# A change to a kernel

A Trainium2 kernel in Tile for eight cores. Each change is traced through the code before it is run; then its result is given, and at the end why.

## The inputs

From the reference program:

~~~python
kernel_name = 'mk_xattn_ffn_d1_seqx_r2_d04bd8'
~~~

The reference program's inputs, by name, type and shape, before any split over the cores:

~~~text
x: bfloat16 [4, 2048, 512]
ctx_768: bfloat16 [4, 77, 384]
L0_xattn_Wq: bfloat16 [512, 512]
L0_xattn_bq: bfloat16 [512]
L0_xattn_Wk: bfloat16 [384, 512]
L0_xattn_bk: bfloat16 [512]
L0_xattn_Wv: bfloat16 [384, 512]
L0_xattn_bv: bfloat16 [512]
L0_xattn_Wo: bfloat16 [512, 512]
L0_xattn_bo: bfloat16 [512]
L0_ffn_expert_embeddings: bfloat16 [8, 512]
L0_ffn_first_linear: bfloat16 [8, 1024, 512]
L0_ffn_second_linear: bfloat16 [8, 512, 1024]
~~~

## The kernel

This version passes the check below.

~~~python
import concourse.bass as bass
from concourse import mybir
from concourse.libnrt import CoreAddress, get_dma_mask_from_physical, logical_to_physical_core_id
BF = mybir.dt.bfloat16
F32 = mybir.dt.float32
I32 = mybir.dt.int32
A = mybir.AluOpType
AF = mybir.ActivationFunctionType
AX = mybir.AxisListType
G8 = [list(range(8))]
NT = 8
CAP = 160
Q = CAP // 16
SK = 77
BIG = 1.0e6
EPS = 1e-5
def input_shard_spec():
    return {}
def kernel(tc, ins, outs):
    nc = tc.nc
    V, S, P, T = nc.vector, nc.scalar, nc.gpsimd, nc.tensor
    x = ins["x"][:, :, :].rearrange("b s d -> (b s) d")
    out = outs[0][:, :, :].rearrange("b s d -> (b s) d")
    xv = x.rearrange("(c p r) d -> r p c d", p=128, r=8)
    ov = out.rearrange("(c p r) d -> c p r d", p=128, r=8)
    pid = nc.partition_id()
    sb = nc.dram_tensor("h_send", [8 * CAP, 512], BF, kind="Internal")
    yb = nc.dram_tensor("y_recv", [8 * CAP, 512], BF, kind="Internal")
    keep = tc.alloc_tile_pool(name="keep", bufs=1)
    attn = tc.alloc_tile_pool(name="attn", bufs=1)
    work = tc.alloc_tile_pool(name="work", bufs=2)
    xt = keep.tile([128, NT, 512], BF, name="xt")
    ctx = attn.tile([128, 3, 384], BF, name="ctx")
    ctxf = ins["ctx_768"][:, :, :].rearrange("b s d -> (b s) d")
    brow = attn.tile([16, 128], BF, name="brow")
    borow = attn.tile([1, 512], BF, name="borow")
    wk = attn.tile([128, 3, 512], BF, name="wk")
    wv = attn.tile([128, 3, 512], BF, name="wv")
    wq = attn.tile([128, 4, 512], BF, name="wq")
    wo = attn.tile([128, 4, 512], BF, name="wo")
    emb = attn.tile([8, 512], BF, name="emb")
    w1r = attn.tile([128, 8, 512], BF, name="w1r")
    w2r = attn.tile([128, 4, 1024], BF, name="w2r")
    for b in range(3):
        n = min(128, 308 - b * 128)
        nc.sync.dma_start(out=ctx[0:n, b, :], in_=ctxf[b * 128 : b * 128 + n, :])
    nc.sync.dma_start(out=wk[:], in_=ins["L0_xattn_Wk"][:, :].rearrange("(k p) d -> p k d", p=128))
    nc.sync.dma_start(out=xt[:, 0:2, :], in_=xv[bass.ds(pid, 1), :, 0:2, :].rearrange("o p c d -> (o p) c d"))
    nc.sync.dma_start(out=wq[:], in_=ins["L0_xattn_Wq"][:, :].rearrange("(k p) d -> p k d", p=128))
    for i, nm in enumerate(["bq", "bk", "bv", "bo"]):
        nc.scalar.dma_start(out=brow[4 * i : 4 * i + 4, :], in_=ins["L0_xattn_" + nm][:].rearrange("(g p) -> g p", p=128))
    nc.scalar.dma_start(out=borow[:], in_=ins["L0_xattn_bo"][:].rearrange("(o d) -> o d", o=1))
    nc.scalar.dma_start(out=emb[:], in_=ins["L0_ffn_expert_embeddings"][:, :])
    nc.sync.dma_start(out=wv[:], in_=ins["L0_xattn_Wv"][:, :].rearrange("(k p) d -> p k d", p=128))
    nc.sync.dma_start(out=wo[:], in_=ins["L0_xattn_Wo"][:, :].rearrange("(k p) d -> p k d", p=128))
    for b in range(1, 4):
        nc.sync.dma_start(
            out=xt[:, 2 * b : 2 * b + 2, :], in_=xv[bass.ds(pid, 1), :, 2 * b : 2 * b + 2, :].rearrange("o p c d -> (o p) c d")
        )
    nc.sync.dma_start(
        out=w1r[:], in_=ins["L0_ffn_first_linear"][bass.ds(pid, 1), :, :].rearrange("o (t p) h -> p (o t) h", p=128)
    )
    nc.sync.dma_start(
        out=w2r[:], in_=ins["L0_ffn_second_linear"][bass.ds(pid, 1), :, :].rearrange("o (t p) i -> p (o t) i", p=128)
    )
    ident = keep.tile([128, 128], BF, name="ident")
    V.memset(ident[:], 0.0)
    P.affine_select(out=ident[:], in_=ident[:], pattern=[[-1, 128]], compare_op=A.not_equal, fill=1.0, base=0, channel_multiplier=1)
    lst = keep.tile([128, 128], BF, name="lst")
    V.memset(lst[:], 1.0)
    P.affine_select(out=lst[:], in_=lst[:], pattern=[[1, 128]], compare_op=A.is_gt, fill=0.0, base=0, channel_multiplier=-1)
    ones = keep.tile([128, 128], BF, name="ones")
    V.memset(ones[:], 1.0)
    band = keep.tile([128, 16], F32, name="band")
    V.memset(band[:], 0.0)
    P.affine_select(out=band[:], in_=band[:], pattern=[[1, 16]], compare_op=A.not_equal, fill=1.0, base=-8, channel_multiplier=0)
    ohp = keep.tile([128, 8], F32, name="ohp")
    V.tensor_copy(out=ohp[:], in_=band[:, bass.ds(8 - pid, 8)])
    ecap_i = keep.tile([128, 8], I32, name="ecap_i")
    P.iota(ecap_i[:], pattern=[[CAP, 8]], base=0, channel_multiplier=0)
    ecap = keep.tile([128, 8], F32, name="ecap")
    V.tensor_copy(out=ecap[:], in_=ecap_i[:])
    ind = keep.tile([128, 3, 4], BF, name="ind")
    V.memset(ind[:], 1.0)
    P.affine_select(out=ind[:], in_=ind[:], pattern=[[128, 3], [-96, 4]], compare_op=A.is_ge, fill=0.0, base=0, channel_multiplier=1)
    P.affine_select(out=ind[:], in_=ind[:], pattern=[[-128, 3], [96, 4]], compare_op=A.is_ge, fill=0.0, base=SK - 1, channel_multiplier=-1)
    zt = keep.tile([128, Q, 512], BF, name="zt")
    P.memset(zt[:], 0.0)
    nc.scalar.dma_start(out=sb[:, :].rearrange("(p q) d -> p q d", p=128), in_=zt[:])
    yt = keep.tile([128, NT, 2, 512], BF, name="yt")
    P.memset(yt[:], 0.0)
    KB = attn.tile([128, 4, 4, 384], BF, name="KB")
    V.memset(KB[:], 0.0)
    VB = attn.tile([128, 4, 3, 4, 132], BF, name="VB")
    V.memset(VB[:], 0.0)
    psA = tc.alloc_tile_pool(name="psA", bufs=1, space=bass.MemoryType.PSUM)
    def pt():
        return psA.tile([128, 4, 128], BF, name="t", tag="t", bufs=1)
    def pm():
        return psA.tile([128, 512], F32, name="m", tag="m", bufs=2)
    def pr():
        return psA.tile([128, 2, 8], F32, name="r", tag="r", bufs=1)
    bcol = attn.tile([128, 16], F32, name="bcol")
    t = pt()
    T.transpose(t[:, 0, 0:16], brow[:], ident[0:16, 0:16])
    V.tensor_copy(out=bcol[:], in_=t[:, 0, 0:16])
    ET = attn.tile([128, 4, 8], BF, name="ET")
    t = pt()
    for k in range(4):
        T.transpose(t[:, k, 0:8], emb[:, k * 128 : (k + 1) * 128], ident[0:8, 0:8])
    V.tensor_copy(out=ET[:], in_=t[:, :, 0:8])
    ctxT = attn.tile([128, 3, 384], BF, name="ctxT")
    for b in range(3):
        n = min(128, 308 - b * 128)
        t = pt()
        for k in range(3):
            T.transpose(t[:, k, 0:n], ctx[0:n, b, k * 128 : (k + 1) * 128], ident[0:n, 0:n])
        S.copy(out=ctxT[:, :, b * 128 : b * 128 + n], in_=t[:, 0:3, 0:n])
    for g in range(4):
        m = pm()
        for k in range(3):
            T.matmul(m[:, 0:308], lhsT=wk[:, k, g * 128 : (g + 1) * 128], rhs=ctxT[:, k, 0:308], start=k == 0, stop=k == 2)
        for h in range(4):
            r = slice(32 * h, 32 * h + 32)
            V.tensor_scalar(
                out=KB[r, :, g, 96 * h : 96 * h + SK],
                in0=m[r, 0:308].rearrange("p (b s) -> p b s", b=4),
                scalar1=bcol[r, 4 + g : 5 + g],
                scalar2=None,
                op0=A.add,
            )
    for j in range(3):
        for b in range(4):
            V.tensor_copy(out=VB[:, b, j, :, 128:132], in_=ind[:, j : j + 1, :].to_broadcast([128, 4, 4]))
    VSEG = [(0, 0, 77, 0, 0), (1, 0, 32, 0, 96), (1, 32, 64, 1, 0), (1, 64, 77, 1, 32), (2, 0, 64, 1, 64), (2, 64, 77, 2, 0), (3, 0, 32, 2, 32), (3, 32, 64, 2, 64), (3, 64, 77, 2, 96)]
    def build_v(b):
        m = pm()
        for k in range(3):
            T.matmul(m[0:SK, :], lhsT=ctxT[:, k, b * SK : (b + 1) * SK], rhs=wv[:, k, :], start=k == 0, stop=k == 2)
        mv4 = m[:, :].rearrange("p (g h d) -> p g h d", g=4, h=4)
        for i, (h, k0, k1, j, p0) in enumerate(VSEG):
            o = VB[p0 : p0 + k1 - k0, b, j, :, 32 * h : 32 * h + 32]
            S.copy(out=o, in_=mv4[k0:k1, :, h, :])
    build_v(0)
    woT = attn.tile([128, 4, 512], BF, name="woT")
    for k in range(4):
        t = pt()
        for d in range(4):
            T.transpose(t[:, d, :], wo[:, k, d * 128 : (d + 1) * 128], ident[:])
        S.copy(out=woT[:, :, k * 128 : (k + 1) * 128], in_=t[:])
    woE = attn.tile([128, 2, 4, 8], BF, name="woE")
    m = pm()
    for k in range(4):
        for d in range(4):
            T.matmul(m[:, k * 8 : k * 8 + 8], lhsT=woT[:, d, k * 128 : (k + 1) * 128], rhs=ET[:, d, :], start=d == 0, stop=d == 3)
    mE = m[:, 0:32].rearrange("p (k e) -> p k e", k=4)
    V.tensor_copy(out=woE[:, 0], in_=mE)
    V.tensor_tensor(out=woE[:, 1], in0=mE, in1=woE[:, 0], op=A.subtract)
    bvb = attn.tile([128, 8, 128], BF, name="bvb")
    V.tensor_copy(out=bvb[:], in_=bcol[:, 8:16].unsqueeze(2).to_broadcast([128, 8, 128]))
    bob = attn.tile([128, 512], F32, name="bob")
    m = pm()
    for k in range(4):
        T.matmul(m[:], lhsT=bvb[:, k, :], rhs=wo[:, k, :], start=k == 0, stop=False)
    T.matmul(m[:], lhsT=ones[0:1, :], rhs=borow[:], start=False, stop=True)
    V.tensor_copy(out=bob[:], in_=m[:])
    ebs = attn.tile([128, 2, 8], F32, name="ebs")
    m = pm()
    for k in range(4):
        T.matmul(m[:, 0:8], lhsT=bvb[:, k, :], rhs=woE[:, 0, k, :], start=k == 0, stop=False)
        T.matmul(m[:, 0:8], lhsT=bvb[:, k, :], rhs=woE[:, 1, k, :], start=False, stop=False)
        T.matmul(m[:, 0:8], lhsT=bvb[:, 4 + k, :], rhs=ET[:, k, :], start=False, stop=k == 3)
    V.tensor_copy(out=ebs[:, 0, :], in_=m[:, 0:8])
    m = pm()
    for k in range(4):
        T.matmul(m[:, 0:8], lhsT=ones[:], rhs=ET[:, k, :], start=k == 0, stop=k == 3)
    V.tensor_scalar(out=ebs[:, 1, :], in0=m[:, 0:8], scalar1=-1.0, scalar2=None, op0=A.mult)
    mk = keep.tile([128, NT, 8], BF, name="mk")
    oh1 = keep.tile([128, NT, 8], F32, name="oh1")
    oh2 = keep.tile([128, NT, 8], F32, name="oh2")
    tb = keep.tile([128, NT, 8], F32, name="tb")
    wts = keep.tile([128, NT, 2], F32, name="wts")
    idxi = keep.tile([128, NT, 2], I32, name="idxi")
    x1 = keep.tile([128, NT, 512], F32, name="x1")
    cum = keep.tile([128, NT, 8], BF, name="cum")
    V.memset(cum[:, 0, :], 0.0)
    epst = keep.tile([128, 1], F32, name="epst")
    V.memset(epst[:], EPS)
    def rsqrt(o, m):
        ln = work.tile([128, 2], F32, name="ln", tag="ln")
        S.activation(out=ln[:], in_=m[:, :, 1], func=AF.Ln, bias=epst[:])
        S.activation(out=o[:], in_=ln[:], func=AF.Exp, scale=-0.5)
    def bc(ap, n=8):
        return ap.unsqueeze(2).to_broadcast([128, 2, n])
    def be(ap):
        return ap.unsqueeze(1).to_broadcast([128, 2, 8])
    for b in range(4):
        if b:
            build_v(b)
        cs = slice(2 * b, 2 * b + 2)
        xT = work.tile([128, 4, 256], BF, name="xT")
        xnT = work.tile([128, 4, 256], BF, name="xnT")
        st = work.tile([128, 2, 6], F32, name="st")
        mv = work.tile([128, 2, 2], F32, name="mv")
        rstd = work.tile([128, 2], F32, name="rstd")
        xn = work.tile([128, 2, 512], BF, name="xn")
        xb = work.tile([128, 2, 512], F32, name="xb")
        for i in range(2):
            c = 2 * b + i
            V.bn_stats(out=st[:, i, :], in_=xt[:, c, :])
            V.bn_aggr(out=mv[:, i, :], in_=st[:, i, :])
        rsqrt(rstd, mv)
        for i in range(2):
            c = 2 * b + i
            t = pt()
            for k in range(4):
                T.transpose(t[:, k, :], xt[:, c, k * 128 : (k + 1) * 128], ident[:])
            S.copy(out=xT[:, :, i * 128 : (i + 1) * 128], in_=t[:])
            V.tensor_scalar(out=xn[:, i, :], in0=xt[:, c, :], scalar1=mv[:, i, 0:1], scalar2=rstd[:, i : i + 1], op0=A.subtract, op1=A.mult)
            t = pt()
            for k in range(4):
                T.transpose(t[:, k, :], xn[:, i, k * 128 : (k + 1) * 128], ident[:])
            V.tensor_copy(out=xnT[:, :, i * 128 : (i + 1) * 128], in_=t[:])
            P.tensor_tensor(out=xb[:, i, :], in0=xt[:, c, :], in1=bob[:], op=A.add)
        qT = work.tile([128, 4, 256], BF, name="qT")
        for gp in range(2):
            m = pm()
            for gg in range(2):
                g = 2 * gp + gg
                for k in range(4):
                    T.matmul(m[:, gg * 256 : gg * 256 + 256], lhsT=wq[:, k, g * 128 : (g + 1) * 128], rhs=xnT[:, k, :], start=k == 0, stop=k == 3)
            for gg in range(2):
                g = 2 * gp + gg
                S.activation(out=qT[:, g, :], in_=m[:, gg * 256 : gg * 256 + 256], func=AF.Identity, bias=bcol[:, g : g + 1])
        PT = work.tile([128, 12, 256], BF, name="PT")
        for s2 in range(6):
            s = psA.tile([128, 2, 256], F32, name="s", tag="s", bufs=2)
            for u in range(2):
                g, j = divmod(2 * s2 + u, 3)
                T.matmul(s[:, u, :], lhsT=KB[:, b, g, j * 128 : (j + 1) * 128], rhs=qT[:, g, :], start=True, stop=True)
            S.activation(out=PT[:, 2 * s2 : 2 * s2 + 2, :], in_=s[:], func=AF.Exp, scale=32 ** -0.5)
        L = pr()
        st2 = work.tile([128, 2, 6], F32, name="st2")
        mv2 = work.tile([128, 2, 2], F32, name="mv2")
        rstd2 = work.tile([128, 2], F32, name="rstd2")
        for i in range(2):
            c = 2 * b + i
            o = psA.tile([128, 2, 512], F32, name="o", tag="o", bufs=1)
            for g in range(4):
                oo = o[:, g // 2, (g % 2) * 132 : (g % 2) * 132 + 132]
                for j in range(3):
                    T.matmul(oo, lhsT=PT[:, 3 * g + j, i * 128 : (i + 1) * 128], rhs=VB[:, b, j, g, :], start=j == 0, stop=j == 2)
            rs = work.tile([128, 4, 4], F32, name="rs")
            on = work.tile([128, 512], BF, name="on")
            for gp in range(2):
                ov4 = o[:, gp, 0:264].rearrange("p (g w) -> p g w", g=2)
                V.reciprocal(out=rs[:, 2 * gp : 2 * gp + 2, :], in_=ov4[:, :, 128:132])
                V.tensor_tensor(
                    out=on[:, gp * 256 : gp * 256 + 256].rearrange("p (g h d) -> p g h d", g=2, h=4),
                    in0=ov4[:, :, 0:128].rearrange("p g (h d) -> p g h d", h=4),
                    in1=rs[:, 2 * gp : 2 * gp + 2, :].unsqueeze(3).to_broadcast([128, 2, 4, 32]),
                    op=A.mult,
                )
            t = pt()
            for k in range(4):
                T.transpose(t[:, k, :], on[:, k * 128 : (k + 1) * 128], ident[:])
            oT = work.tile([128, 4, 128], BF, name="oT")
            S.copy(out=oT[:], in_=t[:])
            m = pm()
            for k in range(4):
                T.matmul(m[:], lhsT=oT[:, k, :], rhs=wo[:, k, :], start=k == 0, stop=k == 3)
            for k in range(4):
                T.matmul(L[:, i, :], lhsT=xT[:, k, i * 128 : (i + 1) * 128], rhs=ET[:, k, :], start=k == 0, stop=False)
                T.matmul(L[:, i, :], lhsT=oT[:, k, :], rhs=woE[:, 0, k, :], start=False, stop=False)
                T.matmul(L[:, i, :], lhsT=oT[:, k, :], rhs=woE[:, 1, k, :], start=False, stop=k == 3)
            V.tensor_tensor(out=x1[:, c, :], in0=m[:], in1=xb[:, i, :], op=A.add)
            V.bn_stats(out=st2[:, i, :], in_=x1[:, c, :])
            V.bn_aggr(out=mv2[:, i, :], in_=st2[:, i, :])
        rsqrt(rstd2, mv2)
        hh = work.tile([128, 2, 512], BF, name="hh")
        for i in range(2):
            c = 2 * b + i
            V.tensor_scalar(out=hh[:, i, :], in0=x1[:, c, :], scalar1=mv2[:, i, 0:1], scalar2=rstd2[:, i : i + 1], op0=A.subtract, op1=A.mult)
        d = work.tile([128, 2, 8], F32, name="d")
        d2 = work.tile([128, 2, 8], F32, name="d2")
        mx = work.tile([128, 2, 4], F32, name="mx")
        V.tensor_tensor(out=d[:], in0=L[:], in1=be(ebs[:, 0, :]), op=A.add)
        V.tensor_tensor(out=d2[:], in0=be(ebs[:, 1, :]), in1=bc(mv2[:, :, 0]), op=A.mult)
        V.tensor_tensor(out=d[:], in0=d[:], in1=d2[:], op=A.add)
        V.tensor_tensor(out=d[:], in0=d[:], in1=bc(rstd2[:]), op=A.mult)
        V.tensor_reduce(out=mx[:, :, 0], in_=d[:], axis=AX.X, op=A.max)
        V.tensor_tensor(out=oh1[:, cs, :], in0=d[:], in1=bc(mx[:, :, 0]), op=A.is_equal)
        V.scalar_tensor_tensor(out=d2[:], in0=oh1[:, cs, :], scalar=-1e30, in1=d[:], op0=A.mult, op1=A.add)
        V.tensor_reduce(out=mx[:, :, 1], in_=d2[:], axis=AX.X, op=A.max)
        V.tensor_tensor(out=oh2[:, cs, :], in0=d2[:], in1=bc(mx[:, :, 1]), op=A.is_equal)
        V.tensor_tensor(out=mx[:, :, 2], in0=mx[:, :, 1], in1=mx[:, :, 0], op=A.subtract)
        ex = work.tile([128, 2], F32, name="ex")
        S.activation(out=ex[:], in_=mx[:, :, 2], func=AF.Exp)
        V.tensor_scalar(out=mx[:, :, 3], in0=ex[:], scalar1=1.0, scalar2=None, op0=A.add)
        V.reciprocal(out=wts[:, cs, 0], in_=mx[:, :, 3])
        V.tensor_tensor(out=wts[:, cs, 1], in0=ex[:], in1=wts[:, cs, 0], op=A.mult)
        v2 = work.tile([128, 2], F32, name="v2")
        V.tensor_scalar(out=v2[:], in0=wts[:, cs, 1], scalar1=0.0, scalar2=None, op0=A.is_gt)
        V.tensor_tensor(out=oh2[:, cs, :], in0=oh2[:, cs, :], in1=bc(v2[:]), op=A.mult)
        V.tensor_tensor(out=mk[:, cs, :], in0=oh1[:, cs, :], in1=oh2[:, cs, :], op=A.add)
        for i in range(2):
            c = 2 * b + i
            if c + 1 < NT:
                V.tensor_tensor(out=cum[:, c + 1, :], in0=cum[:, c, :], in1=mk[:, c, :], op=A.add)
        pos = pr()
        for i in range(2):
            c = 2 * b + i
            T.matmul(pos[:, i, :], lhsT=lst[:], rhs=mk[:, c, :], start=True, stop=False)
            T.matmul(pos[:, i, :], lhsT=ones[:], rhs=cum[:, c, :], start=False, stop=True)
        V.tensor_scalar(out=d2[:], in0=pos[:], scalar1=float(CAP), scalar2=BIG, op0=A.is_ge, op1=A.mult)
        V.tensor_tensor(out=tb[:, cs, :], in0=pos[:], in1=be(ecap[:]), op=A.add)
        V.tensor_tensor(out=tb[:, cs, :], in0=tb[:, cs, :], in1=d2[:], op=A.add)
        idf = work.tile([128, 2, 2], F32, name="idf")
        V.tensor_tensor(out=d[:], in0=oh1[:, cs, :], in1=tb[:, cs, :], op=A.mult)
        V.tensor_reduce(out=idf[:, :, 0], in_=d[:], axis=AX.X, op=A.add)
        V.tensor_tensor(out=d[:], in0=oh2[:, cs, :], in1=tb[:, cs, :], op=A.mult)
        V.tensor_reduce(out=idf[:, :, 1], in_=d[:], axis=AX.X, op=A.add)
        V.tensor_scalar(out=v2[:], in0=v2[:], scalar1=-BIG, scalar2=BIG, op0=A.mult, op1=A.add)
        V.tensor_tensor(out=idf[:, :, 1], in0=idf[:, :, 1], in1=v2[:], op=A.add)
        V.tensor_copy(out=idxi[:, cs, :], in_=idf[:])
        for i in range(2):
            c = 2 * b + i
            for k in range(2):
                P.indirect_dma_start(
                    out=sb[:, :],
                    out_offset=bass.IndirectOffsetOnAxis(ap=idxi[:, c, k : k + 1], axis=0),
                    in_=hh[:, i, :],
                    in_offset=None,
                    bounds_check=8 * CAP - 1,
                    oob_is_err=False,
                )
    w1T = keep.tile([128, 4, 1024], BF, name="w1T")
    w2T = keep.tile([128, 8, 512], BF, name="w2T")
    for it in range(8):
        t = pt()
        for k in range(4):
            T.transpose(t[:, k, :], w1r[:, it, k * 128 : (k + 1) * 128], ident[:])
        (V.tensor_copy if it % 2 else S.copy)(out=w1T[:, :, it * 128 : (it + 1) * 128], in_=t[:])
    for ht in range(4):
        for ip in range(2):
            t = pt()
            for k in range(4):
                T.transpose(t[:, k, :], w2r[:, ht, (4 * ip + k) * 128 : (4 * ip + k + 1) * 128], ident[:])
            (V.tensor_copy if ip else S.copy)(out=w2T[:, 4 * ip : 4 * ip + 4, ht * 128 : (ht + 1) * 128], in_=t[:])
    mg = keep.tile([128, 8, 64], BF, name="mg")
    rvh = keep.tile([128, Q, 512], BF, name="rvh")
    with tc.collective(replica_groups=G8, shared_outs=[mg[:], rvh[:]], sems=2) as cc:
        inc = cc.remote_dma_broadcast_einops(
            mg[:], mk[:].rearrange("p c e -> p (c e)"), remote_sem=cc.sems[0], repeat="R p f -> S p R f"
        )
        inc2 = cc.remote_dma_broadcast_einops(
            rvh[:], sb[:, :], remote_sem=cc.sems[1], rearrange="R (S q a) d -> S (R a) q d", sizes={"S": 8, "q": Q, "a": 16}
        )
        cc.wait_inc(cc.sems[0], inc, acquire=[mg[:]])
        cc.wait_inc(cc.sems[1], inc2, acquire=[rvh[:]])
    psA.release()
    work.release()
    attn.release()
    ffn = tc.alloc_tile_pool(name="ffn", bufs=1)
    psB = tc.alloc_tile_pool(name="psB", bufs=1, space=bass.MemoryType.PSUM)
    hsT = ffn.tile([128, 4, Q * 128], BF, name="hsT")
    ysb = ffn.tile([128, Q, 512], BF, name="ysb")
    for q in range(Q):
        t = psB.tile([128, 4, 128], BF, name="t2", tag="t2", bufs=2)
        for k in range(4):
            T.transpose(t[:, k, :], rvh[:, q, k * 128 : (k + 1) * 128], ident[:])
        (V.tensor_copy if q % 2 else S.copy)(out=hsT[:, :, q * 128 : (q + 1) * 128], in_=t[:])
    for q0 in range(0, Q, 4):
        nq = min(4, Q - q0)
        it = ffn.tile([128, 8, 512], BF, name="it", tag="it", bufs=2)
        for mi in range(8):
            m = psB.tile([128, 512], F32, name="m1", tag="m1", bufs=3)
            for k in range(4):
                T.matmul(m[:, 0 : nq * 128], lhsT=w1T[:, k, mi * 128 : (mi + 1) * 128], rhs=hsT[:, k, q0 * 128 : (q0 + nq) * 128], start=k == 0, stop=k == 3)
            if mi % 2:
                V.tensor_scalar(out=it[:, mi, 0 : nq * 128], in0=m[:, 0 : nq * 128], scalar1=0.0, scalar2=None, op0=A.max)
            else:
                S.activation(out=it[:, mi, 0 : nq * 128], in_=m[:, 0 : nq * 128], func=AF.Relu)
        for q in range(q0, q0 + nq):
            m = psB.tile([128, 512], F32, name="m2", tag="m2", bufs=3)
            for mi in range(8):
                T.matmul(m[:], lhsT=it[:, mi, (q - q0) * 128 : (q - q0 + 1) * 128], rhs=w2T[:, mi, :], start=mi == 0, stop=mi == 7)
            (V.tensor_copy if q % 2 else S.copy)(out=ysb[:, q, :], in_=m[:])
    e_r = ffn.tile([128, 9, 64], F32, name="e_r")
    V.memset(e_r[:, 0, :], 0.0)
    for r in range(8):
        V.tensor_tensor(out=e_r[:, r + 1, :], in0=e_r[:, r, :], in1=mg[:, r, :], op=A.add)
    sbf = ffn.tile([128, 64], BF, name="sbf")
    V.tensor_copy(out=sbf[:], in_=e_r[:, 8, :])
    crun = ffn.tile([128, NT, 8], BF, name="crun")
    V.memset(crun[:, 0, :], 0.0)
    for c in range(NT - 1):
        V.tensor_tensor(out=crun[:, c + 1, :], in0=crun[:, c, :], in1=sbf[:, c * 8 : c * 8 + 8], op=A.add)
    gp_ = psB.tile([128, 512], F32, name="m2", tag="m2", bufs=3)
    T.matmul(gp_[:, 0:64], lhsT=lst[:], rhs=sbf[:], start=True, stop=False)
    T.matmul(gp_[:, 0:64], lhsT=ones[:], rhs=crun[:].rearrange("p c e -> p (c e)"), start=False, stop=True)
    V.tensor_tensor(out=e_r[:, 0:8, :], in0=e_r[:, 0:8, :], in1=gp_[:, 0:64].unsqueeze(1).to_broadcast([128, 8, 64]), op=A.add)
    kp = ffn.tile([128, 8, 64], BF, name="kp")
    V.scalar_tensor_tensor(out=kp[:], in0=e_r[:, 0:8, :], scalar=1024.0, in1=mg[:], op0=A.is_lt, op1=A.mult)
    kt = psB.tile([128, 512], F32, name="m2", tag="m2", bufs=3)
    T.matmul(kt[:], lhsT=ones[:], rhs=kp[:].rearrange("p r f -> p (r f)"), start=True, stop=True)
    kre = ffn.tile([128, 8, 8], F32, name="kre")
    V.tensor_reduce(out=kre[:], in_=kt[:].rearrange("p (r c e) -> p r e c", r=8, c=8), axis=AX.X, op=A.add)
    ksel = ffn.tile([128, 8, 8], F32, name="ksel")
    lim = ffn.tile([128, 8], F32, name="lim")
    V.tensor_tensor(out=ksel[:], in0=kre[:], in1=ohp[:].unsqueeze(2).to_broadcast([128, 8, 8]), op=A.mult)
    V.tensor_reduce(out=lim[:], in_=ksel[:].rearrange("p r e -> p e r"), axis=AX.X, op=A.add)
    V.tensor_tensor(out=lim[:], in0=lim[:], in1=ecap[:], op=A.add)
    cmp = ffn.tile([128, NT, 8], F32, name="cmp")
    kw = ffn.tile([128, NT, 2], F32, name="kw")
    cm2 = ffn.tile([128, NT, 8], F32, name="cm2")
    V.tensor_tensor(out=cmp[:], in0=tb[:], in1=lim[:].unsqueeze(1).to_broadcast([128, NT, 8]), op=A.is_lt)
    V.tensor_tensor(out=cm2[:], in0=cmp[:], in1=oh1[:], op=A.mult)
    V.tensor_reduce(out=kw[:, :, 0], in_=cm2[:], axis=AX.X, op=A.add)
    V.tensor_tensor(out=cm2[:], in0=cmp[:], in1=oh2[:], op=A.mult)
    V.tensor_reduce(out=kw[:, :, 1], in_=cm2[:], axis=AX.X, op=A.add)
    V.tensor_tensor(out=kw[:], in0=kw[:], in1=wts[:], op=A.mult)
    with tc.collective(replica_groups=G8, shared_outs=[yb[:, :]], sems=1) as cc:
        inc = cc.remote_dma_broadcast_einops(
            yb[:, :], ysb[:], remote_sem=cc.sems[0], rearrange="R (S a) q d -> S (R q a) d", sizes={"S": 8, "q": Q, "a": 16}
        )
        cc.wait_inc(cc.sems[0], inc, acquire=[yb[:, :]])
    z = ffn.tile([128, NT, 512], BF, name="z")
    ob = ffn.tile([128, NT, 7, 512], BF, name="ob")
    for c in range(NT):
        for k in range(2):
            P.indirect_dma_start(
                out=yt[:, c, k, :],
                out_offset=None,
                in_=yb[:, :],
                in_offset=bass.IndirectOffsetOnAxis(ap=idxi[:, c, k : k + 1], axis=0),
                bounds_check=8 * CAP - 1,
                oob_is_err=False,
            )
        f = ffn.tile([128, 512], F32, name="f", tag="f", bufs=2)
        V.scalar_tensor_tensor(out=f[:], in0=yt[:, c, 0, :], scalar=kw[:, c, 0:1], in1=x1[:, c, :], op0=A.mult, op1=A.add)
        V.scalar_tensor_tensor(out=z[:, c, :], in0=yt[:, c, 1, :], scalar=kw[:, c, 1:2], in1=f[:], op0=A.mult, op1=A.add)
    with tc.collective(replica_groups=G8, shared_outs=[ob[:]], sems=8) as cc:
        for arm in tc.SwitchCoreId([mybir.EngineType.Pool]):
            r = arm.logical % 8
            base = arm.logical - r
            tgt = logical_to_physical_core_id(base, arm.node_id_4)
            tp = CoreAddress.from_physical(tgt)
            if r:
                mask = get_dma_mask_from_physical(arm.pa.phys, tgt)
                for c in range(NT):
                    cc.remote_dma(ob[:, c, r - 1, :], z[:, c, :], remote_sem=cc.sems[c], pid=tp.pnc, routing_id=tp.rid, dma_engine_mask=mask)
            else:
                cc.wait_entry_barrier(synchronizes=[])
                n = sum(
                    bin(get_dma_mask_from_physical(logical_to_physical_core_id(base + s, arm.node_id_4), tgt)).count("1")
                    for s in range(1, 8)
                )
                for c in range(NT):
                    cc.wait_inc(cc.sems[c], n, acquire=[ob[:, c]])
    for c in range(NT):
        nc.scalar.dma_start(out=ov[c][:, 0, :], in_=z[:, c, :], cond=(pid == 0))
        nc.sync.dma_start(out=ov[c][:, 1:8, :], in_=ob[:, c], cond=(pid == 0))
    psB.release()
    ffn.release()
    keep.release()
~~~

## The check

Each version is built for the chip and then run in the instruction-level simulator with its race detector on. The run must end, and the outputs must be finite and agree with the reference within bounds. A version can fail by a data race, a semaphore race, a deadlock, NaN or inf, wrong values, a read of memory that it has not written, or a refusal by the build. The simulator fills memory that was never written with NaN and refuses most reads of bytes that still belong to an earlier tile. Tile gives a tile its slot at its first write; tiles of one tag take their slots in the order in which the code first writes them, while other ready work may be reordered; a deadlock over slots is found when the kernel is built. The race detector takes semaphore waits and drains, with what follows from them, as order. Queue order serves between TensorE's matmuls and transposes, except in the row-tile case below; on another engine it does not order a compute instruction's write after an earlier compute instruction's read, whatever the distance. It also counts as data races, when nothing orders them, two engines on one PSUM bank and 32-partition quadrant, reads included; two matmuls from different row tiles of one tiling mode into one bank and quadrant; and two Pool instructions in which different Q7 cores both read or both write the same 16 partitions, the cores being counted from each operand's start partition. A wait on an engine's compute instruction covers its earlier compute instructions. Most reads of SBUF or PSUM bytes last written under another tensor's name are refused, padding included.

## Change 1, to the kernel above

~~~diff
--- before.py
+++ after.py
@@ -29,6 +29,7 @@
     keep = tc.alloc_tile_pool(name="keep", bufs=1)
     attn = tc.alloc_tile_pool(name="attn", bufs=1)
     work = tc.alloc_tile_pool(name="work", bufs=2)
+    S.preload_act_table_set("natural_log_exp_and_others")
     xt = keep.tile([128, NT, 512], BF, name="xt")
     ctx = attn.tile([128, 3, 384], BF, name="ctx")
     ctxf = ins["ctx_768"][:, :, :].rearrange("b s d -> (b s) d")
@@ -95,11 +96,10 @@
     V.memset(VB[:], 0.0)
     psA = tc.alloc_tile_pool(name="psA", bufs=1, space=bass.MemoryType.PSUM)
     def pt():
-        return psA.tile([128, 4, 128], BF, name="t", tag="t", bufs=1)
+        return psA.tile([128, 4, 256], BF, name="t", tag="t", bufs=2)
     def pm():
-        return psA.tile([128, 512], F32, name="m", tag="m", bufs=2)
-    def pr():
-        return psA.tile([128, 2, 8], F32, name="r", tag="r", bufs=1)
+        return psA.tile([128, 512], F32, name="m", tag="m", bufs=3)
+    rl = psA.tile([128, 2, NT, 8], F32, name="rl")
     bcol = attn.tile([128, 16], F32, name="bcol")
     t = pt()
     T.transpose(t[:, 0, 0:16], brow[:], ident[0:16, 0:16])
@@ -137,17 +137,19 @@
         m = pm()
         for k in range(3):
             T.matmul(m[0:SK, :], lhsT=ctxT[:, k, b * SK : (b + 1) * SK], rhs=wv[:, k, :], start=k == 0, stop=k == 2)
-        mv4 = m[:, :].rearrange("p (g h d) -> p g h d", g=4, h=4)
+        vs = work.tile([SK, 512], BF, name="vs", tag="vs")
+        S.copy(out=vs[:], in_=m[0:SK, :])
+        mv4 = vs[:].rearrange("p (g h d) -> p g h d", g=4, h=4)
         for i, (h, k0, k1, j, p0) in enumerate(VSEG):
             o = VB[p0 : p0 + k1 - k0, b, j, :, 32 * h : 32 * h + 32]
-            S.copy(out=o, in_=mv4[k0:k1, :, h, :])
+            P.tensor_copy(out=o, in_=mv4[k0:k1, :, h, :])
     build_v(0)
     woT = attn.tile([128, 4, 512], BF, name="woT")
     for k in range(4):
         t = pt()
         for d in range(4):
-            T.transpose(t[:, d, :], wo[:, k, d * 128 : (d + 1) * 128], ident[:])
-        S.copy(out=woT[:, :, k * 128 : (k + 1) * 128], in_=t[:])
+            T.transpose(t[:, d, 0:128], wo[:, k, d * 128 : (d + 1) * 128], ident[:])
+        S.copy(out=woT[:, :, k * 128 : (k + 1) * 128], in_=t[:, :, 0:128])
     woE = attn.tile([128, 2, 4, 8], BF, name="woE")
     m = pm()
     for k in range(4):
@@ -210,18 +212,19 @@
             V.bn_stats(out=st[:, i, :], in_=xt[:, c, :])
             V.bn_aggr(out=mv[:, i, :], in_=st[:, i, :])
         rsqrt(rstd, mv)
-        for i in range(2):
-            c = 2 * b + i
-            t = pt()
-            for k in range(4):
-                T.transpose(t[:, k, :], xt[:, c, k * 128 : (k + 1) * 128], ident[:])
-            S.copy(out=xT[:, :, i * 128 : (i + 1) * 128], in_=t[:])
+        t = pt()
+        for i in range(2):
+            for k in range(4):
+                T.transpose(t[:, k, i * 128 : (i + 1) * 128], xt[:, 2 * b + i, k * 128 : (k + 1) * 128], ident[:])
+        S.copy(out=xT[:], in_=t[:])
+        t = pt()
+        for i in range(2):
+            c = 2 * b + i
             V.tensor_scalar(out=xn[:, i, :], in0=xt[:, c, :], scalar1=mv[:, i, 0:1], scalar2=rstd[:, i : i + 1], op0=A.subtract, op1=A.mult)
-            t = pt()
-            for k in range(4):
-                T.transpose(t[:, k, :], xn[:, i, k * 128 : (k + 1) * 128], ident[:])
-            V.tensor_copy(out=xnT[:, :, i * 128 : (i + 1) * 128], in_=t[:])
+            for k in range(4):
+                T.transpose(t[:, k, i * 128 : (i + 1) * 128], xn[:, i, k * 128 : (k + 1) * 128], ident[:])
             P.tensor_tensor(out=xb[:, i, :], in0=xt[:, c, :], in1=bob[:], op=A.add)
+        V.tensor_copy(out=xnT[:], in_=t[:])
         qT = work.tile([128, 4, 256], BF, name="qT")
         for gp in range(2):
             m = pm()
@@ -234,57 +237,61 @@
                 S.activation(out=qT[:, g, :], in_=m[:, gg * 256 : gg * 256 + 256], func=AF.Identity, bias=bcol[:, g : g + 1])
         PT = work.tile([128, 12, 256], BF, name="PT")
         for s2 in range(6):
-            s = psA.tile([128, 2, 256], F32, name="s", tag="s", bufs=2)
+            s = pm()[:].rearrange("p (u f) -> p u f", u=2)
             for u in range(2):
                 g, j = divmod(2 * s2 + u, 3)
                 T.matmul(s[:, u, :], lhsT=KB[:, b, g, j * 128 : (j + 1) * 128], rhs=qT[:, g, :], start=True, stop=True)
-            S.activation(out=PT[:, 2 * s2 : 2 * s2 + 2, :], in_=s[:], func=AF.Exp, scale=32 ** -0.5)
-        L = pr()
+            S.activation(out=PT[:, 2 * s2 : 2 * s2 + 2, :], in_=s, func=AF.Exp, scale=32 ** -0.5)
+        L = rl[:, 0, cs, :]
         st2 = work.tile([128, 2, 6], F32, name="st2")
         mv2 = work.tile([128, 2, 2], F32, name="mv2")
         rstd2 = work.tile([128, 2], F32, name="rstd2")
-        for i in range(2):
-            c = 2 * b + i
-            o = psA.tile([128, 2, 512], F32, name="o", tag="o", bufs=1)
-            for g in range(4):
-                oo = o[:, g // 2, (g % 2) * 132 : (g % 2) * 132 + 132]
-                for j in range(3):
-                    T.matmul(oo, lhsT=PT[:, 3 * g + j, i * 128 : (i + 1) * 128], rhs=VB[:, b, j, g, :], start=j == 0, stop=j == 2)
+        to = pt()
+        for i in range(2):
+            c = 2 * b + i
             rs = work.tile([128, 4, 4], F32, name="rs")
             on = work.tile([128, 512], BF, name="on")
             for gp in range(2):
-                ov4 = o[:, gp, 0:264].rearrange("p (g w) -> p g w", g=2)
-                V.reciprocal(out=rs[:, 2 * gp : 2 * gp + 2, :], in_=ov4[:, :, 128:132])
+                o = psA.tile([128, 2, 132], F32, name="o", tag="o", bufs=2)
+                for gg in range(2):
+                    g = 2 * gp + gg
+                    for j in range(3):
+                        T.matmul(o[:, gg, :], lhsT=PT[:, 3 * g + j, i * 128 : (i + 1) * 128], rhs=VB[:, b, j, g, :], start=j == 0, stop=j == 2)
+                V.reciprocal(out=rs[:, 2 * gp : 2 * gp + 2, :], in_=o[:, :, 128:132])
                 V.tensor_tensor(
                     out=on[:, gp * 256 : gp * 256 + 256].rearrange("p (g h d) -> p g h d", g=2, h=4),
-                    in0=ov4[:, :, 0:128].rearrange("p g (h d) -> p g h d", h=4),
+                    in0=o[:, :, 0:128].rearrange("p g (h d) -> p g h d", h=4),
                     in1=rs[:, 2 * gp : 2 * gp + 2, :].unsqueeze(3).to_broadcast([128, 2, 4, 32]),
                     op=A.mult,
                 )
-            t = pt()
-            for k in range(4):
-                T.transpose(t[:, k, :], on[:, k * 128 : (k + 1) * 128], ident[:])
-            oT = work.tile([128, 4, 128], BF, name="oT")
-            S.copy(out=oT[:], in_=t[:])
+            for k in range(4):
+                T.transpose(to[:, k, i * 128 : (i + 1) * 128], on[:, k * 128 : (k + 1) * 128], ident[:])
+        oT = work.tile([128, 4, 256], BF, name="oT")
+        S.copy(out=oT[:], in_=to[:])
+        for i in range(2):
+            c = 2 * b + i
+            ts = slice(i * 128, (i + 1) * 128)
             m = pm()
             for k in range(4):
-                T.matmul(m[:], lhsT=oT[:, k, :], rhs=wo[:, k, :], start=k == 0, stop=k == 3)
-            for k in range(4):
-                T.matmul(L[:, i, :], lhsT=xT[:, k, i * 128 : (i + 1) * 128], rhs=ET[:, k, :], start=k == 0, stop=False)
-                T.matmul(L[:, i, :], lhsT=oT[:, k, :], rhs=woE[:, 0, k, :], start=False, stop=False)
-                T.matmul(L[:, i, :], lhsT=oT[:, k, :], rhs=woE[:, 1, k, :], start=False, stop=k == 3)
+                T.matmul(m[:], lhsT=oT[:, k, ts], rhs=wo[:, k, :], start=k == 0, stop=k == 3)
+            for k in range(4):
+                T.matmul(L[:, i, :], lhsT=xT[:, k, ts], rhs=ET[:, k, :], start=k == 0, stop=False)
+                T.matmul(L[:, i, :], lhsT=oT[:, k, ts], rhs=woE[:, 0, k, :], start=False, stop=False)
+                T.matmul(L[:, i, :], lhsT=oT[:, k, ts], rhs=woE[:, 1, k, :], start=False, stop=k == 3)
             V.tensor_tensor(out=x1[:, c, :], in0=m[:], in1=xb[:, i, :], op=A.add)
             V.bn_stats(out=st2[:, i, :], in_=x1[:, c, :])
             V.bn_aggr(out=mv2[:, i, :], in_=st2[:, i, :])
         rsqrt(rstd2, mv2)
         hh = work.tile([128, 2, 512], BF, name="hh")
-        for i in range(2):
-            c = 2 * b + i
-            V.tensor_scalar(out=hh[:, i, :], in0=x1[:, c, :], scalar1=mv2[:, i, 0:1], scalar2=rstd2[:, i : i + 1], op0=A.subtract, op1=A.mult)
+        nmr = work.tile([128, 2], F32, name="nmr")
+        V.scalar_tensor_tensor(out=nmr[:], in0=mv2[:, :, 0], scalar=-1.0, in1=rstd2[:], op0=A.mult, op1=A.mult)
+        for i in range(2):
+            c = 2 * b + i
+            S.activation(out=hh[:, i, :], in_=x1[:, c, :], func=AF.Identity, scale=rstd2[:, i : i + 1], bias=nmr[:, i : i + 1])
         d = work.tile([128, 2, 8], F32, name="d")
         d2 = work.tile([128, 2, 8], F32, name="d2")
         mx = work.tile([128, 2, 4], F32, name="mx")
-        V.tensor_tensor(out=d[:], in0=L[:], in1=be(ebs[:, 0, :]), op=A.add)
+        V.tensor_tensor(out=d[:], in0=L, in1=be(ebs[:, 0, :]), op=A.add)
         V.tensor_tensor(out=d2[:], in0=be(ebs[:, 1, :]), in1=bc(mv2[:, :, 0]), op=A.mult)
         V.tensor_tensor(out=d[:], in0=d[:], in1=d2[:], op=A.add)
         V.tensor_tensor(out=d[:], in0=d[:], in1=bc(rstd2[:]), op=A.mult)
@@ -307,13 +314,13 @@
             c = 2 * b + i
             if c + 1 < NT:
                 V.tensor_tensor(out=cum[:, c + 1, :], in0=cum[:, c, :], in1=mk[:, c, :], op=A.add)
-        pos = pr()
+        pos = rl[:, 1, cs, :]
         for i in range(2):
             c = 2 * b + i
             T.matmul(pos[:, i, :], lhsT=lst[:], rhs=mk[:, c, :], start=True, stop=False)
             T.matmul(pos[:, i, :], lhsT=ones[:], rhs=cum[:, c, :], start=False, stop=True)
-        V.tensor_scalar(out=d2[:], in0=pos[:], scalar1=float(CAP), scalar2=BIG, op0=A.is_ge, op1=A.mult)
-        V.tensor_tensor(out=tb[:, cs, :], in0=pos[:], in1=be(ecap[:]), op=A.add)
+        V.tensor_scalar(out=d2[:], in0=pos, scalar1=float(CAP), scalar2=BIG, op0=A.is_ge, op1=A.mult)
+        V.tensor_tensor(out=tb[:, cs, :], in0=pos, in1=be(ecap[:]), op=A.add)
         V.tensor_tensor(out=tb[:, cs, :], in0=tb[:, cs, :], in1=d2[:], op=A.add)
         idf = work.tile([128, 2, 2], F32, name="idf")
         V.tensor_tensor(out=d[:], in0=oh1[:, cs, :], in1=tb[:, cs, :], op=A.mult)
@@ -336,17 +343,19 @@
                 )
     w1T = keep.tile([128, 4, 1024], BF, name="w1T")
     w2T = keep.tile([128, 8, 512], BF, name="w2T")
-    for it in range(8):
+    for it in range(4):
         t = pt()
-        for k in range(4):
-            T.transpose(t[:, k, :], w1r[:, it, k * 128 : (k + 1) * 128], ident[:])
-        (V.tensor_copy if it % 2 else S.copy)(out=w1T[:, :, it * 128 : (it + 1) * 128], in_=t[:])
-    for ht in range(4):
+        for u in range(2):
+            for k in range(4):
+                T.transpose(t[:, k, u * 128 : (u + 1) * 128], w1r[:, 2 * it + u, k * 128 : (k + 1) * 128], ident[:])
+        (V.tensor_copy if it % 2 else S.copy)(out=w1T[:, :, it * 256 : (it + 1) * 256], in_=t[:])
+    for hp in range(2):
         for ip in range(2):
             t = pt()
-            for k in range(4):
-                T.transpose(t[:, k, :], w2r[:, ht, (4 * ip + k) * 128 : (4 * ip + k + 1) * 128], ident[:])
-            (V.tensor_copy if ip else S.copy)(out=w2T[:, 4 * ip : 4 * ip + 4, ht * 128 : (ht + 1) * 128], in_=t[:])
+            for u in range(2):
+                for k in range(4):
+                    T.transpose(t[:, k, u * 128 : (u + 1) * 128], w2r[:, 2 * hp + u, (4 * ip + k) * 128 : (4 * ip + k + 1) * 128], ident[:])
+            (V.tensor_copy if ip else S.copy)(out=w2T[:, 4 * ip : 4 * ip + 4, hp * 256 : (hp + 1) * 256], in_=t[:])
     mg = keep.tile([128, 8, 64], BF, name="mg")
     rvh = keep.tile([128, Q, 512], BF, name="rvh")
     with tc.collective(replica_groups=G8, shared_outs=[mg[:], rvh[:]], sems=2) as cc:
@@ -427,40 +436,38 @@
         cc.wait_inc(cc.sems[0], inc, acquire=[yb[:, :]])
     z = ffn.tile([128, NT, 512], BF, name="z")
     ob = ffn.tile([128, NT, 7, 512], BF, name="ob")
-    for c in range(NT):
-        for k in range(2):
-            P.indirect_dma_start(
-                out=yt[:, c, k, :],
-                out_offset=None,
-                in_=yb[:, :],
-                in_offset=bass.IndirectOffsetOnAxis(ap=idxi[:, c, k : k + 1], axis=0),
-                bounds_check=8 * CAP - 1,
-                oob_is_err=False,
-            )
-        f = ffn.tile([128, 512], F32, name="f", tag="f", bufs=2)
-        V.scalar_tensor_tensor(out=f[:], in0=yt[:, c, 0, :], scalar=kw[:, c, 0:1], in1=x1[:, c, :], op0=A.mult, op1=A.add)
-        V.scalar_tensor_tensor(out=z[:, c, :], in0=yt[:, c, 1, :], scalar=kw[:, c, 1:2], in1=f[:], op0=A.mult, op1=A.add)
     with tc.collective(replica_groups=G8, shared_outs=[ob[:]], sems=8) as cc:
-        for arm in tc.SwitchCoreId([mybir.EngineType.Pool]):
-            r = arm.logical % 8
-            base = arm.logical - r
-            tgt = logical_to_physical_core_id(base, arm.node_id_4)
-            tp = CoreAddress.from_physical(tgt)
-            if r:
-                mask = get_dma_mask_from_physical(arm.pa.phys, tgt)
-                for c in range(NT):
+        for c in range(NT):
+            for k in range(2):
+                P.indirect_dma_start(
+                    out=yt[:, c, k, :],
+                    out_offset=None,
+                    in_=yb[:, :],
+                    in_offset=bass.IndirectOffsetOnAxis(ap=idxi[:, c, k : k + 1], axis=0),
+                    bounds_check=8 * CAP - 1,
+                    oob_is_err=False,
+                )
+            f = ffn.tile([128, 512], F32, name="f", tag="f", bufs=2)
+            V.scalar_tensor_tensor(out=f[:], in0=yt[:, c, 0, :], scalar=kw[:, c, 0:1], in1=x1[:, c, :], op0=A.mult, op1=A.add)
+            V.scalar_tensor_tensor(out=z[:, c, :], in0=yt[:, c, 1, :], scalar=kw[:, c, 1:2], in1=f[:], op0=A.mult, op1=A.add)
+            for arm in tc.SwitchCoreId([mybir.EngineType.Pool]):
+                r = arm.logical % 8
+                base = arm.logical - r
+                tgt = logical_to_physical_core_id(base, arm.node_id_4)
+                tp = CoreAddress.from_physical(tgt)
+                if r:
+                    mask = get_dma_mask_from_physical(arm.pa.phys, tgt)
                     cc.remote_dma(ob[:, c, r - 1, :], z[:, c, :], remote_sem=cc.sems[c], pid=tp.pnc, routing_id=tp.rid, dma_engine_mask=mask)
-            else:
-                cc.wait_entry_barrier(synchronizes=[])
-                n = sum(
-                    bin(get_dma_mask_from_physical(logical_to_physical_core_id(base + s, arm.node_id_4), tgt)).count("1")
-                    for s in range(1, 8)
-                )
-                for c in range(NT):
+                else:
+                    if c == 0:
+                        cc.wait_entry_barrier(synchronizes=[])
+                    n = sum(
+                        bin(get_dma_mask_from_physical(logical_to_physical_core_id(base + s, arm.node_id_4), tgt)).count("1")
+                        for s in range(1, 8)
+                    )
                     cc.wait_inc(cc.sems[c], n, acquire=[ob[:, c]])
-    for c in range(NT):
-        nc.scalar.dma_start(out=ov[c][:, 0, :], in_=z[:, c, :], cond=(pid == 0))
-        nc.sync.dma_start(out=ov[c][:, 1:8, :], in_=ob[:, c], cond=(pid == 0))
+            nc.scalar.dma_start(out=ov[c][:, 0, :], in_=z[:, c, :], cond=(pid == 0))
+            nc.sync.dma_start(out=ov[c][:, 1:8, :], in_=ob[:, c], cond=(pid == 0))
     psB.release()
     ffn.release()
     keep.release()
~~~

### Trace

1. The hunks, in order.
   - `S.preload_act_table_set(...)` is added; it touches no tile.
   - PSUM pool: `t` grows to `[128, 4, 256]` BF with bufs=2, `m` goes to bufs=3, and `pr()` is replaced by one tile `rl` `[128, 2, NT, 8]` F32.
   - `build_v`: PSUM goes to a new `vs` `[77, 512]` BF (work pool, 2 slots) on ScalarE. Nine `P.tensor_copy` then fill VB.
   - woT: slices `0:128` of the wider `t`.
   - Loop head: one `t` holds both halves of xT, another both halves of xnT.
   - Scores use `pm()` instead of tag `s`; `L` and `pos` are slices of `rl`; `o` becomes `[128, 2, 132]` with bufs=2.
   - `to`/`oT` cover both halves; hh moves to ScalarE with a new `nmr`.
   - w1T and w2T: two blocks per PSUM tile.
   - Tail: gathers, combine, switch and stores go into one loop inside the last collective.

2. PSUM space. `t` is 4*256*2 = 2048 B, one bank, times 2. `m` takes 3. `rl` is 2*8*8*4 = 512 B, padded to one bank. `o` is 2*132*4 = 1056 B, one bank, times 2. That makes 2+3+1+2 = 8 banks, exactly the eight available. It fits.

3. SBUF space. keep sums to about 80,992 B and attn to about 71,104 B. One work slot is about 25.3 KB with `oT` 2048, `vs` 1024 and `nmr`, so about 50.6 KB for two. The total is about 202.7 KB against about 212,800 B usable, roughly 10 KB free. This closes.

4. `rl` puts all router groups in one bank. Can one group's `start=True` spoil another? The Trainium skill's PSUM page says that a first matmul clears the bits of the whole bank, not the data. For b=0, `L[:, 0, :]` runs 12 matmuls to `stop=k == 3`, then `L[:, 1, :]`, then `pos[:, 0, :]` (2), then `pos[:, 1, :]` (2). Each group is closed before the next begins, so cleared bits meet only finished data. Same-bank TensorE accesses within one tile keep queue order, and VectorE reads are serialized against them. For b=3, `cs` is 6:8, inside NT. The open-group suspicion closes.

5. `o`: gg=0 runs j=0..2 and stops before gg=1 starts, in one bank. VectorE reads columns 0:132 of both, all of them written. No later matmul adds onto gg=0.

6. Slots. Does `to = pt()` hold a slot too early? Its first write is the transpose of `on` for i=0, after the xT and xnT tiles. No other `t` tile lies between that write and `S.copy(out=oT[:], in_=to[:])`. Each `m` tile has one consuming stage before the next three are needed. No cycle over slots appears.

7. Indices. `t[:, k, i * 128 : (i + 1) * 128]` has k=0..3 and i=0..1, filling 256 columns; `xT[:]` is `[128, 4, 256]`. For w1T, it=3, u=1 takes `w1r[:, 7]` to columns 896:1024. For w2T, hp=1, u=1, ip=1, k=3 takes `w2r[:, 3, 896:1024]` to `w2T[:, 7, 384:512]`. Both match the old layout. ET reads only `0:8` and ctxT only `0:n`, which were written.

8. hh: `nmr` = -mean*rstd, and Identity with scale rstd and bias nmr gives (x-mean)*rstd. Routing uses `L`, not hh. The table set holds exp and ln, with identity in every set as filler. Values are unchanged up to rounding.

9. `build_v` on Pool. `S.copy(out=vs[:], in_=m[0:SK, :])` writes 77 partitions and the segments read at most 77. All operands are in SBUF, so Pool may use them. Start/length pairs are 0/77, 96/32, 0/32, 32/13, 64/64, 0/13, 32/32, 64/32 and 96/13, within their quadrant bounds. VB values equal the earlier ones.

10. The same copies by Q7 core: do different cores touch the same 16 partitions in two of them? The check counts cores from each operand's start partition.
   - Segment 1, `(0, 0, 77, 0, 0)`: reads start at 0, so core 2 reads vs partitions 32-47. Writes start at 0, so core 2 writes VB 32-47.
   - Segment 3, `(1, 32, 64, 1, 0)`: reads start at 32, so core 0 reads vs 32-47.
   - Segment 4, `(1, 64, 77, 1, 32)`: core 0 reads vs 64-76, which core 4 read in segment 1. Core 0 writes VB 32-44, which core 2 wrote in segment 1.
   - Segment 5, `(2, 0, 64, 1, 64)`: core 0 writes VB 64-79, where core 4 wrote in segment 1.
   
   So both-read and both-write pairs on different cores exist.

11. Does something order them? All nine depend on the one `S.copy` into `vs`, and they only read `vs`. Their VB destinations differ in j, in h columns or in partitions: segment 1 writes j=0, columns 0:32; segment 4 writes j=1, columns 32:64. The bytes are disjoint, so no data dependency calls for a semaphore between segments 1 and 3, or 1 and 4. The Trainium skill's GPSIMD page says consecutive Pool instructions are no barrier: a core starts instruction N+1 once its own share of N is done. Core 0 can therefore be in segment 3 on vs 32-47 while core 2 is still in segment 1 on them. The bytes never overlap, but the check counts this pairing as a data race. No printed line orders the copies. The old `S.copy` form had no Q7 cores, so the exposure is new. It occurs first in `build_v(0)`.

12. `P.tensor_tensor(out=xb...)` starts at partition 0 on all operands, so core 2 works on 32-47. Beside segment 4 of `build_v(b)`, where core 0 writes 32-44, the pairing repeats.

13. Tail. `cc.sems[c]` is distinct for each c, with the same n per wait. Core 0 runs `wait_entry_barrier` at c=0, then waits c by c; senders never wait on core 0's later trips, so no cycle shows. `ob[:, c]` is read after `wait_inc` with acquire, and `z[:, c, :]` is never rewritten. `f` rotates over two slots freed by the z op. How the collective treats general work inside its body is not printed; nothing visible fails.

14. Weighing. PSUM banks, router groups, indices, slots and tail hold on the printed lines. The fault is the set of nine offset Pool copies: different Q7 cores read and write the same 16-partition groups with no wait between. It is met in the first `build_v`, ahead of the rest. The remaining doubt is whether the builder puts waits between these copies unasked. The forecast is a data race.

Verdict before the run: it fails with a data race (chance of passing: 39 in 100).

### Result

The version passed the check.

## Why change 1 passed

A near version was refused by the build:

~~~text
ValueError: Not enough space for pool "psA" with 20 kb per partition, max_allocated=0 in MemoryType.PSUM. There was 8 banks left
Pool allocated at kernel.py:110
~~~

From that version to this one (the hunks that bear on the fault; 5 others are left out):

~~~diff
--- before.py
+++ after.py
@@ -97,5 +97,5 @@
     psA = tc.alloc_tile_pool(name="psA", bufs=1, space=bass.MemoryType.PSUM)
     def pt():
-        return psA.tile([128, 4, 128], BF, name="t", tag="t", bufs=4)
+        return psA.tile([128, 4, 256], BF, name="t", tag="t", bufs=2)
     def pm():
         return psA.tile([128, 512], F32, name="m", tag="m", bufs=3)
@@ -149,6 +149,6 @@
         t = pt()
         for d in range(4):
-            T.transpose(t[:, d, :], wo[:, k, d * 128 : (d + 1) * 128], ident[:])
-        S.copy(out=woT[:, :, k * 128 : (k + 1) * 128], in_=t[:])
+            T.transpose(t[:, d, 0:128], wo[:, k, d * 128 : (d + 1) * 128], ident[:])
+        S.copy(out=woT[:, :, k * 128 : (k + 1) * 128], in_=t[:, :, 0:128])
     woE = attn.tile([128, 2, 4, 8], BF, name="woE")
     m = pm()
~~~

The tightest limit is PSUM. A pool slot is padded to a whole 2 KiB bank (Tile's padding rule), and the Trainium skill's PSUM page gives 8 banks per partition. `psA` now needs 2 for `t` (4·256·2 = 2048 B each, exactly a bank), 3 for `m`, 1 for `rl` (512 B, padded) and 2 for `o` (1056 B, padded): 8 of 8. The old kernel also used 8: `t` 1, `m` 2, `r` 1, `s` 2, and 2 for its two-bank `o`.

The near version asked for `[128, 4, 128]` with `bufs=4`. Each such tile is 1024 B but still takes a bank, so 4+3+1+2 = 10 banks, which is the message's "20 kb per partition" against "8 banks left". `[128, 4, 256]` with `bufs=2` holds the same bytes in two full banks. The woT block fills only half of such a tile, so it must write and copy `0:128`, as it does.

The nine offset Pool copies in `build_v` raised no race report. Likely Tile put waits between them, since its model is that it generates all semaphores; the emitted waits are not printed. The near version was refused before any run, so it says nothing about them.

The trace in hindsight. Step 11 went wrong. Its core arithmetic in step 10 is sound: for `P.tensor_copy(out=o, in_=mv4[k0:k1, :, h, :])`, segments 1 and 3 do read `vs` partitions 32-47 with different cores. But from disjoint bytes it concluded that nothing orders the copies, assuming that Tile waits only for overlapping bytes. No printed line shows that, and Tile's stated job of generating every semaphore spoke against it; step 14 admitted the doubt and still ranked the race first. The pass shows that the detector found no unordered pair; it settles nothing about the chip, where the hazard is real if unordered. Step 12's repeat with `xb` falls with it.

Step 13 says core 0 "waits c by c". A default `cc.wait_inc` executes nothing and holds no engine; core 0's later accesses to `ob[:, c]`, here the `nc.sync` store, wait for the count. Its finding of no cycle stands. Step 2's 8 banks, the decisive sum, was right.

To carry over. When PSUM tiles are retagged or widened, count banks with every slot rounded up to 2 KiB, since half-bank tiles cost as much as full ones. For offset Pool copies in Tile, find the Q7 core overlap, but do not infer from disjoint bytes alone that the builder leaves the copies unordered.
